# A change to a kernel

A Trainium2 kernel in raw Bass. Each change is traced through the code before it is run; then its result is given, and at the end why.

## The inputs

From the reference program:

~~~python
kernel_name = 'mk_gnn_resnorm_d1_gnn_r8_0db782'
_drawn_inputs = setup_inputs
def setup_inputs(seed: int=0):
    np.random.seed(seed)
    _w = jnp.asarray
    def _rec_inputs():
        import jax
        import jax.numpy as jnp
        _gk = jax.random.key(seed)
        x = -0.0001006 + 1 * jax.random.normal(jax.random.fold_in(_gk, 1), (6250, 96), jnp.float32)
        src = jax.random.randint(jax.random.fold_in(_gk, 2), (100000,), 0, 6250, jnp.int32)
        dst = jax.random.randint(jax.random.fold_in(_gk, 3), (100000,), 0, 6250, jnp.int32)
        _o = jnp.argsort(dst, stable=True)
        src = src[_o]
        dst = dst[_o]
        edge_attr_96 = 5.93493e-05 + 1.00006 * jax.random.normal(jax.random.fold_in(_gk, 11), (100000, 96), jnp.float32)
        return (x, src, dst, edge_attr_96)
    x, src, dst, edge_attr_96 = _rec_inputs()
    def _L0_gnn_setup():
        import jax, jax.numpy as jnp
        import numpy as np
        N_NODES = 6250
        N_EDGES = 100000
        IN_DIM = 96
        NUM_HEADS = 8
        HEAD_DIM = IN_DIM // NUM_HEADS
        key = jax.random.key(seed)
        ks = jax.random.split(key, 11)
        s = 1.0 / np.sqrt(IN_DIM)
        return {'x': jax.random.normal(ks[0], (N_NODES, IN_DIM), dtype=jnp.float32), 'edge_index': jax.random.randint(ks[1], (2, N_EDGES), 0, N_NODES, dtype=jnp.int64), 'edge_attr': jax.random.normal(ks[2], (N_EDGES, IN_DIM), dtype=jnp.float32), 'Wq': jax.random.normal(ks[3], (IN_DIM, IN_DIM), dtype=jnp.float32) * s, 'bq': jax.random.normal(ks[4], (IN_DIM,), dtype=jnp.float32) * s, 'Wk': jax.random.normal(ks[5], (IN_DIM, IN_DIM), dtype=jnp.float32) * s, 'bk': jax.random.normal(ks[6], (IN_DIM,), dtype=jnp.float32) * s, 'We': jax.random.normal(ks[7], (IN_DIM, IN_DIM), dtype=jnp.float32) * s, 'be': jax.random.normal(ks[8], (IN_DIM,), dtype=jnp.float32) * s, 'Wv': jax.random.normal(ks[9], (IN_DIM, IN_DIM), dtype=jnp.float32) * s, 'bv': jax.random.normal(ks[10], (IN_DIM,), dtype=jnp.float32) * s}
    _L0_gnn_all = _L0_gnn_setup()
    _L0_gnn_in = {k: v for k, v in _L0_gnn_all.items() if k in ('Wq', 'bq', 'Wk', 'bk', 'We', 'be', 'Wv', 'bv')}
    del _L0_gnn_all
    return {'x': x, 'src': src, 'dst': dst, 'edge_attr_96': edge_attr_96, 'L0_gnn_Wq': _L0_gnn_in['Wq'], 'L0_gnn_bq': _L0_gnn_in['bq'], 'L0_gnn_Wk': _L0_gnn_in['Wk'], 'L0_gnn_bk': _L0_gnn_in['bk'], 'L0_gnn_We': _L0_gnn_in['We'], 'L0_gnn_be': _L0_gnn_in['be'], 'L0_gnn_Wv': _L0_gnn_in['Wv'], 'L0_gnn_bv': _L0_gnn_in['bv']}
def setup_inputs(seed=0):
    import zlib
    import numpy as np
    out = dict(_drawn_inputs(seed))
    spreads = {}
    factors = {}
    for name, (base, spread) in spreads.items():
        noise = np.random.default_rng([zlib.crc32(name.encode()), seed]).standard_normal(out[name].shape)
        drawn = base * np.exp(spread * noise) if base else spread * noise
        out[name] = jnp.asarray(drawn.astype(out[name].dtype))
    for name, factor in factors.items():
        out[name] = (out[name] * factor).astype(out[name].dtype)
    return out
~~~

## The kernel

This version passes the check below. Parts that the changes do not touch are left out, as marked.

~~~python
import concourse.bass as bass
from concourse import mybir
from contextlib import ExitStack
P = 128
N = 6250
E = 100000
D = 96
H = 8
HD = D // H
DA = D + 1
T = 8
GE = T * P
NB = 96
TAIL_TILES = (8, 4, 2)
NG = NB + len(TAIL_TILES)
NW = -(-N // P)
NR = (NW + 1) * P
ML = D + H
EPS_Z = 1e-6
EPS_LN = 1e-5
U = 8
CLOSE = 2 * U
TABLE_PACE = {2: 6, 3: 14}
TURNS = NB // U
XG = 4
KV_CHUNKS = (4, 6, 10, 10, 8, 6, 4, 2)
Q_CHUNKS = (10, 10, 10, 10, 5, 5)
OT = NW
QB = 5
QW = 42
QR = 3 * QW
PW = 104
LEFT = 20
BG = 4
NBLK = NB // BG + 1
BC = 3
BW = BC * P
BT = 2 * BG
QRING = 4
EAR = 4
RELR = 2 * BG
NX = NR + 4 * P
BLOCK_STEPS = 11
BLOCK_PLACES = {(0, 1): 0, (0, 2): 1, (0, 3): 2, (0, 4): 3, (0, 5): 4, (1, 0): 5, (1, 1): 6, (2, 0): 7, (2, 1): 8, (2, 2): 9,
                (2, 3): 10, (2, 4): 11}
def chunked(sizes):
    return [(sum(sizes[:c]), size) for c, size in enumerate(sizes)]
def lap(r, k, ring):
    return (U // ring) * r + k // ring + 1
def gnn_program(nc, xT, xrows, src, dst_group, dst_tile, eaT, w_node, w_edge, out):
    f32, bf16, i32 = mybir.dt.float32, mybir.dt.bfloat16, mybir.dt.int32
    ALU, ACT, AX = mybir.AluOpType, mybir.ActivationFunctionType, mybir.AxisListType
    kv_table = nc.dram_tensor("kv_table", (NR, 2 * D), f32, kind="Internal").ap()
    q_table = nc.dram_tensor("q_table", (NR, 3 * D), bf16, kind="Internal").ap()
    rel_table = nc.dram_tensor("rel_table", (NG, GE), bf16, kind="Internal").ap()
    range_table = nc.dram_tensor("range_table", (2, NG, 2), f32, kind="Internal").ap()
    acc_table = nc.dram_tensor("acc_table", (NR, ML), f32, kind="Internal").ap()
    ctx = ExitStack()
    with ctx:
        def sb(name, shape, dt):
            return ctx.enter_context(nc.sbuf_tensor(name, shape, dt))
        def ps(name, shape, dt):
            return ctx.enter_context(nc.psum_tensor(name, shape, dt))
        sems = []
        def sem(name):
            sems.append(ctx.enter_context(nc.semaphore(name)))
            return sems[-1]
# ... lines 68 to 100 left out
        node_id = sb("node_id", [P, 1], f32)
        node_row = sb("node_row", [P, P], f32)
        idx = sb("idx", [P, NG * T], i32)
        ea = sb("ea", [DA, EAR, GE], f32)
        qwin = sb("qwin", [P, QRING, 2, D], bf16)
        place = sb("place", [P, 2, T, PW], f32)
        q_rest = place[:].rearrange("p s t c -> p (s t c)")[:, 0:2 * QB * D].rearrange("p (b j d) -> p b j d", b=2, j=QB)
        qke = sb("qke", [P, T, D], f32)
        logit = sb("logit", [P, T * H], f32)
        clipped = sb("clipped", [P, 2, T * H], f32)
        msg = sb("msg", [P, 2, T, ML], f32)
        accT = sb("accT", [ML, 2, BW], f32)
        accs = sb("accs", [QW, ML], f32)
        xb = sb("xb", [P, 2, BC, D], f32)
        xlast = sb("xlast", [P, 1, D], f32)
        yb = sb("yb", [P, BC, D], f32)
        ob = sb("ob", [P, 2, BC, D], f32)
        rzb = sb("rzb", [P, 2, BC, H], f32)
        bn = sb("bn", [P, BC, 6], f32)
        stat = sb("stat", [P, BC, 2], f32)
        spread = sb("spread", [P, 6, BC], f32)
        psE = ps("psE", [P, 2, 512], f32)
        psQ = ps("psQ", [P, 2, 512], f32)
        psA = ps("psA", [P, 512], f32)
        psT = ps("psT", [P, 2, 512], f32)
        psI = ps("psI", [P, 512], f32)
        ps_ids = psI[:, 0:P]
        kv_banks = [psE[:, 0], psE[:, 1], psA[:], psT[:, 0]]
        turn_banks, conv_banks = [psE[:, 1], psT[:, 0], psQ[:, 0], psQ[:, 1]], [psA[:], psT[:, 1]]
        q_banks = [psQ[:, 0], psQ[:, 1], psT[:, 1], psE[:, 0]]
        w_in, we_in, dst_in, ones_set = sem("w_in"), sem("we_in"), sem("dst_in"), sem("ones_set")
        xt_in = [sem(f"xt_in{c}") for c in range(len(KV_CHUNKS))]
        ids_made, ids_up, zero_set = sem("ids_made"), sem("ids_up"), sem("zero_set")
        kv_mm, kv_up, kv_out = sem("kv_mm"), sem("kv_up"), sem("kv_out")
        q_mm, q_hi, q_r, q_mid, q_up = sem("q_mm"), sem("q_hi"), sem("q_r"), sem("q_mid"), sem("q_up")
        q_out = sem("q_out")
        range_up, range_out, range_in = sem("range_up"), sem("range_out"), sem("range_in")
        tables_chain, tables_up, rel_out = sem("tables_chain"), sem("tables_up"), sem("rel_out")
        idx_in, idx_rest_in = sem("idx_in"), sem("idx_rest_in")
        xg_in = [sem(f"xg_in{i}") for i in range(XG)]
        turned, turned_up, conv_mm, conv_up = sem("turned"), sem("turned_up"), sem("conv_mm"), sem("conv_up")
        kv_in = [sem(f"kv_in{i}") for i in range(U)]
        ea_in = [sem(f"ea_in{i}") for i in range(EAR)]
        rel_in = [sem(f"rel_in{i}") for i in range(RELR)]
        qwin_in = [sem(f"qwin_in{i}") for i in range(QRING)]
        block_up, block_turned = sem("block_up"), sem("block_turned")
        xb_in = [sem(f"xb_in{i}") for i in range(2)]
        xlast_in, ob_out = sem("xlast_in"), sem("ob_out")
        block_steps, block_root = sem("block_steps"), sem("block_root")
        stats_seen = sem("stats_seen")
        window_up, acc_out = sem("window_up"), sem("acc_out")
        e_done, q_done, sum_done = sem("e_done"), sem("q_done"), sem("sum_done")
        pick_done, place_done = sem("pick_done"), sem("place_done")
        e_up, qe_done, t_done = sem("e_up"), sem("qe_done"), sem("t_done")
        qke_done, logit_done = sem("qke_done"), sem("logit_done")
        clip_done, msg_done = sem("clip_done"), sem("msg_done")
        wt_done = sem("wt_done")
        last_root = sem("last_root")
        log_done, fin_done = sem("log_done"), sem("fin_done")
        loads_begun, stores_begun = sem("loads_begun"), sem("stores_begun")
        def column(at):
            return max(0, sum(tiles(n) for n in range(at - at % BG, at)) * T - LEFT)
        def tiles(at):
            return TAIL_TILES[at - NB] if at >= NB else T
        def engine_turns(eng, body, unrolled):
            if unrolled:
                for at in range(NG + 1):
                    body(at // U, at % U, at)
                return
            for at in range(2 * U):
                body(at // U, at % U, at)
            with eng.Fori(2, TURNS - 1) as r:
                for k in range(U):
                    body(r, k, 2 * U + k)
            for at in range(NB - U, NG + 1):
                body(at // U, at % U, at)
        def edge_pass(first):
            def load_rel(sp, g, slot):
                sp.dma_start(rel[0:QR, slot],
                             rel_table[bass.ds(g, 1), :].broadcast_to([QR, GE])).then_inc(rel_in[slot], 16)
            def load_ea(sp, g, slot):
                sp.dma_start(ea[0:D, slot].unsqueeze(1),
                             eaT[bass.ds(g, 1)].rearrange("g d e -> d g e")).then_inc(ea_in[slot], 16)
            def window_rows(sp, g, count):
                return nc.values_load_multi_w_load_instructions(
                    qbase_int[0:1, bass.ds(2 * g, 2 * count)], engines=[sp.engine], min_val=0, max_val=NR - QW)[1]
            def load_windows(sp, slot, bases):
                for h in range(2):
                    sp.dma_start(qwin[0:QR, slot, h],
                                 q_table[bass.ds(bases[h], QW), :].rearrange("p (s d) -> (p s) d", s=3)
                                 ).then_inc(qwin_in[slot], 16)
            with nc.Block() as block:
                @block.sync
                def _(sp):
                    if first:
                        sp.dma_start(idx[:, 0:XG * T], src[:, 0:XG * T]).then_inc(idx_in, 16)
                        sp.dma_start(wn[:], w_node).then_inc(w_in, 16)
                        for c, (tile, size) in enumerate(chunked(KV_CHUNKS)):
                            cols = slice(tile * P, (tile + size) * P)
                            sp.dma_start(xt[0:D, cols], xT[:, cols]).then_inc(xt_in[c], 16)
                            if c == 1:
                                sp.dma_start(dstg[:], dst_group).then_inc(dst_in, 16)
                                sp.dma_start(dstp[:], dst_tile).then_inc(dst_in, 16)
                                sp.dma_start(idx[:, XG * T:], src[:, XG * T:]).then_inc(idx_rest_in, 16)
                        sp.dma_start(we[:], w_edge).then_inc(we_in, 16)
                        for c, (tile, size) in enumerate(chunked(KV_CHUNKS)):
# ... lines 207 to 213 left out
                            if c == 2:
                                sp.wait_ge(range_out, 16)
                                sp.dma_start(ranges_all[:].rearrange("p m c -> p (m c)"),
                                             range_table.rearrange("m g h -> (m g h)").unsqueeze(0)
                                             .broadcast_to([P, 4 * NG])).then_inc(range_in, 16)
                    sp.wait_ge(tables_up, 1)
                    sp.dma_start(rel_table, rel_group[:]).then_inc(rel_out, 16)
                    if first:
                        for c, (tile, size) in enumerate(chunked(Q_CHUNKS)):
                            if c == 0:
                                for g in range(EAR):
                                    load_ea(sp, g, g)
                            sp.wait_ge(q_up, (tile + size) // QB)
                            sp.dma_start(q_table[tile * P:(tile + size) * P, :].rearrange("(p t) f -> p t f", p=P),
                                         q_parts[:, tile:tile + size].rearrange("p t s d -> p t (s d)")
# ... lines 229 to 242 left out
                    def load_rows(q, half):
                        base = sp.value_load(block_int[0:1, bass.ds(q, 1)], min_val=0, max_val=NR - P)
                        sp.dma_start(xb[:, half].rearrange("p t d -> p (t d)"),
                                     xrows[bass.ds(base, BW), :].rearrange("(p t) d -> p (t d)", p=P)
                                     ).then_inc(xb_in[half], 16)
                    def store_rows(q, half, at):
                        base = sp.value_load(block_int[0:1, bass.ds(q, 1)], min_val=0, max_val=NR - P)
                        if at >= 3 * BG:
                            sp.wait_ge(ob_out, 16 * q)
                            sp.sem_inc(stores_begun, 1)
                        sp.wait_ge(fin_done, BC * q + BC)
                        sp.dma_start(out[bass.ds(base, BW), :].rearrange("(p t) d -> p (t d)", p=P),
                                     ob[:, half].rearrange("p t d -> p (t d)")).then_inc(ob_out, 16)
                    ahead = []
                    def loads(r, k, at):
# ... lines 258 to 261 left out
                        sp.sem_inc(loads_begun, 1)
                        if j == 0 and at + QRING < NG:
                            ahead[:] = window_rows(sp, g + QRING, min(BG, NG - at - QRING))
                        if at + QRING < NG:
# ... lines 266 to 269 left out
                            load_rel(sp, g + RELR, k % RELR)
                        if not first:
                            return
                        if j == 0 and at < NB:
                            if at >= 2 * BG:
                                sp.wait_ge(block_steps, BLOCK_STEPS * q - 2 * BLOCK_STEPS + 4)
                                sp.sem_inc(stores_begun, 1)
                            load_rows(q, half)
                        if j == 1 and at >= 2 * BG:
                            store_rows(q - 2, half, at)
                    engine_turns(sp, loads, first)
                    if first:
                        base = sp.value_load(block_int[0:1, bass.ds(NBLK - 1, 1)], min_val=0, max_val=NR - P)
                        sp.dma_start(xlast[:, 0], xrows[bass.ds(base, P), :]).then_inc(xlast_in, 16)
                        store_rows(NBLK - 2, (NBLK - 2) % 2, NG)
                        sp.wait_ge(ob_out, 16 * (NBLK - 1))
                        sp.wait_ge(fin_done, BC * (NBLK - 1) + 1)
                        sp.dma_start(out[bass.ds(base, P), :], ob[:, 0, 0]).then_inc(ob_out, 16)
                        sp.wait_ge(ob_out, 16 * NBLK)
                    else:
                        base = sp.value_load(block_int[0:1, bass.ds(0, 1)], min_val=0, max_val=NR - P)
                        sp.wait_ge(window_up, 1)
                        sp.dma_start(acc_table[bass.ds(base, QW), :], accs[:]).then_inc(acc_out, 16)
                        sp.wait_ge(acc_out, 16)
                @block.gpsimd
                def _(pool):
                    if first:
                        nc.gpsimd.iota(node_id[:], pattern=[[0, 1]], base=0, channel_multiplier=1,
                                       allow_small_or_imprecise_dtypes=True).then_inc(ids_made, 1)
                        nc.gpsimd.iota(node_row[:], pattern=[[1, P]], base=0, channel_multiplier=0,
                                       allow_small_or_imprecise_dtypes=True).then_inc(ids_made, 1)
                    def gathers(at):
                        if at >= U:
                            pool.wait_ge(msg_done, at - U + 1)
                        if first and at >= CLOSE:
                            pool.wait_ge(q_done, at - 1)
                        if first and at == 0:
                            pool.wait_ge(idx_in, 16)
                        if first and at in TABLE_PACE:
                            pool.wait_ge(kv_mm, TABLE_PACE[at])
                        if first and at == XG + 1:
                            pool.wait_ge(q_mm, NR // P // QB // 2)
                        if first and at == XG + 2:
                            pool.wait_ge(turned, XG)
                        if first and at == XG + 3:
                            pool.wait_ge(conv_mm, T // 4 * XG)
                        if first and at == XG:
                            pool.wait_ge(idx_rest_in, 16)
                            pool.wait_ge(kv_out, 16 * len(KV_CHUNKS))
                        k = at % U
                        for t in range(tiles(at)):
                            sources = bass.IndirectOffsetOnAxis(ap=idx[:, at * T + t:at * T + t + 1], axis=0)
                            if first and at < XG:
                                pool.indirect_dma_start(xg[:, k, t], None, xrows, sources).then_inc(xg_in[k], 16)
                            else:
                                pool.indirect_dma_start(kv[:, k, t], None, kv_table, sources
                                                        ).then_inc(kv_in[k], 16)
                    for at in range(NG):
                        gathers(at)
                    for s in range(U):
                        groups = len(range(s, NG, U)) - (1 if first and s < XG else 0)
                        missing = (T - TAIL_TILES[s]) if s < len(TAIL_TILES) else 0
                        pool.wait_ge(kv_in[s], 16 * (T * groups - missing))
                    if first:
                        for s in range(XG):
                            pool.wait_ge(xg_in[s], 16 * T)
                    nc.gpsimd.dma_reset()
                @block.tensor
                def _(pe):
                    if first:
                        pe.wait_ge(w_in, 16)
                        pe.wait_ge(ones_set, 1)
                        for c, (tile, size) in enumerate(chunked(KV_CHUNKS)):
                            pe.wait_ge(xt_in[c], 16)
                            nodes = xt[0:DA, tile * P:(tile + size) * P].rearrange("d (p t) -> d t p", t=size)
                            for t in range(0, size, 2):
                                n = (tile + t) // 2
                                if n >= 4:
                                    pe.wait_ge(kv_up, n - 3)
                                for j in range(2):
                                    last = nc.tensor.matmul(kv_banks[n % 4][:, j * 2 * D:(j + 1) * 2 * D],
                                                            nodes[:, t + j], wn[:, 0:2 * D],
                                                            start=True, stop=True)
                                last.then_inc(kv_mm, 1)
                        pe.wait_ge(kv_up, NR // P // 2)
                        for tile, size in chunked(Q_CHUNKS):
                            nodes = xt[0:DA, tile * P:(tile + size) * P].rearrange("d (p t) -> d t p", t=size)
                            for t in range(0, size, QB):
                                n = (tile + t) // QB
                                if n >= 4:
                                    pe.wait_ge(q_r, n - 3)
                                for j in range(QB):
                                    last = nc.tensor.matmul(q_banks[n % 4][:, j * D:(j + 1) * D],
                                                            nodes[:, t + j], wn[:, 2 * D:3 * D],
                                                            start=True, stop=True)
                                last.then_inc(q_mm, 1)
                        pe.wait_ge(we_in, 16)
                        pe.wait_ge(ones_set, 2)
                        pe.wait_ge(q_r, NR // P // QB)
                    def halves_of(at):
                        return [(h, min(GE // 2, tiles(at) * P - h * GE // 2)) for h in range(-(-tiles(at) * 2 // T))]
                    def edge_rows(r, k, at):
                        g = U * r + k
                        pe.wait_ge(ea_in[k % EAR], 16 * lap(r, k, EAR))
                        if at >= 1:
                            pe.wait_ge(qe_done, g)
                        for h, size in halves_of(at):
                            edge = h * GE // 2
                            last = nc.tensor.matmul(
                                psE[0:D, h, 0:size], we[:], ea[:, k % EAR, edge:edge + size], start=True, stop=True)
                        last.then_inc(e_done, 1)
                    def query_rows(r, k, at):
                        g = U * r + k
                        pe.wait_ge(qwin_in[k % QRING], 32 * lap(r, k, QRING))
                        pe.wait_ge(pick_done, g + 1)
                        for h, size in halves_of(at):
                            last = nc.tensor.matmul(
                                psQ[0:D, h, 0:size], qwin[0:QR, k % QRING, h],
                                pick[0:QR, k % 2, h * GE // 2:h * GE // 2 + size], start=True, stop=True)
                        last.then_inc(q_done, 1)
                    def to_rows(r, k, at):
                        g = U * r + k
                        pe.wait_ge(qe_done, g + 1)
                        for t in range(tiles(at)):
                            last = nc.tensor.transpose(psT[:, t % 2, t // 2 * D:(t // 2 + 1) * D],
                                                       qe[0:D, k % 2, t * P:(t + 1) * P], identity[0:D, 0:D])
                        last.then_inc(t_done, 1)
                    def turn_block(q, half, chunks):
                        pe.wait_ge(block_up, q + 1)
                        nodes = accT[:, half, 0:chunks * P].rearrange("f (p t) -> f t p", t=chunks)
                        for t in range(chunks):
                            last = nc.tensor.transpose(psA[:, t * ML:(t + 1) * ML], nodes[:, t], identity[0:ML, 0:ML])
                        last.then_inc(block_turned, 1)
                    def carry_column(q):
                        return nc.values_load_multi_w_load_instructions(
                            carry_int[0:1, bass.ds(q, 1)], engines=[mybir.EngineType.PE],
                            min_val=0, max_val=BW - 1)[1][0]
                    def products(r, k, at):
                        g = U * r + k
                        if first and BG <= at < NG and at % BG == 0:
                            turn_block(U // BG * r + k // BG - 1, 1 - k // BG, BC)
                        if at + 1 < NG:
                            to_rows(r, k + 1, at + 1)
                        if at + 2 < NG:
                            edge_rows(r, k + 2, at + 2)
                            query_rows(r, k + 2, at + 2)
                        if at < NG:
                            s = k % 2
                            if first and at % BG == 0:
                                if at >= BG:
                                    pe.wait_ge(block_steps, BLOCK_STEPS * (U // BG) * r + BLOCK_STEPS * (k // BG - 1) + 3)
                                nc.tensor.matmul(psA[0:ML, 0:BW], blank[:, 0:ML], blank[:], start=True, stop=False)
                                if at >= BG:
                                    nc.tensor.matmul(psA[0:ML, 0:1], identity[0:ML, 0:ML],
                                                     accT[:, 1 - k // BG, bass.ds(carry_column(U // BG * r + k // BG), 1)],
                                                     start=False, stop=False)
                            pe.wait_ge(msg_done, g + 1)
                            for t in range(tiles(at)):
                                if first:
                                    off = column(at)
                                    opens, closes = False, t == tiles(at) - 1 and (at % BG == BG - 1 or at == NG - 1)
                                else:
                                    off = 0
                                    opens, closes = at == 0 and t == 0, at == NG - 1 and t == tiles(at) - 1
                                last = nc.tensor.matmul(psA[0:ML, off:off + PW], msg[:, s, t], place[:, s, t],
                                                        start=opens, stop=closes)
                            last.then_inc(sum_done, 1)
                    if first:
                        pe.wait_ge(ids_up, 2)
                        for n in range(2 * XG):
                            pe.wait_ge(xg_in[n // 2], 16 * T)
                            if n >= 4:
                                pe.wait_ge(turned_up, n - 3)
                            for t in range(4):
                                last = nc.tensor.transpose(turn_banks[n % 4][0:D, t * P:(t + 1) * P],
                                                           xg[:, n // 2, 4 * (n % 2) + t], identity[:])
                            last.then_inc(turned, 1)
                        def convert(g):
                            turned_x = xt[0:DA, g * GE:(g + 1) * GE]
                            for b in range(T // 2):
                                n = T // 2 * g + b
                                if n >= 2:
                                    pe.wait_ge(conv_up, n - 1)
                                for j in range(2):
                                    last = nc.tensor.matmul(conv_banks[n % 2][:, j * 2 * D:(j + 1) * 2 * D],
                                                            turned_x[:, (2 * b + j) * P:(2 * b + j + 1) * P],
                                                            wn[:, 0:2 * D], start=True, stop=True)
                                last.then_inc(conv_mm, 1)
                        pe.wait_ge(turned_up, 2 * XG)
                    edge_rows(0, 0, 0)
                    if first:
# ... lines 461 to 463 left out
                    if first:
                        pe.wait_ge(conv_up, T // 2 * XG)
                    to_rows(0, 0, 0)
                    edge_rows(0, 1, 1)
# ... lines 468 to 471 left out
                    else:
                        pe.wait_ge(block_up, 1)
                        nc.tensor.transpose(psA[0:QW, 0:ML], accT[:, 0, 0:QW], identity[0:ML, 0:ML]
                                            ).then_inc(block_turned, 1)
                @block.scalar
                def _(act):
                    if first:
                        nc.scalar.preload_act_table_set("natural_log_exp_and_others")
                        for n in range(NR // P // 2):
                            act.wait_ge(kv_mm, n + 1)
                            nc.scalar.activation(
                                kv_stage[:, 2 * n:2 * n + 2],
                                kv_banks[n % 4][:, 0:4 * D].rearrange("p (j f) -> p j f", j=2), ACT.Copy
                            ).then_inc(kv_up, 1)
                    if first:
                        def leading(n):
                            act.wait_ge(q_mm, n + 1)
                            nc.scalar.activation(
                                q_parts[:, n * QB:(n + 1) * QB, 0],
                                q_banks[n % 4][:, 0:QB * D].rearrange("p (j f) -> p j f", j=QB), ACT.Copy,
                                scale=float(HD) ** -0.5).then_inc(q_hi, 1)
                        leading(0)
                        for n in range(NR // P // QB):
# ... lines 495 to 499 left out
                    if first:
                        for n in range(2 * XG):
                            act.wait_ge(turned, n + 1)
                            nc.scalar.activation(xt[0:D, n * 4 * P:(n + 1) * 4 * P], turn_banks[n % 4][0:D, :],
                                                 ACT.Copy).then_inc(turned_up, 1)
                    def block_rstd(q, count):
                        act.wait_ge(block_steps, BLOCK_STEPS * q + 7)
                        nc.scalar.activation(spread[:, 1, 0:count], spread[:, 0, 0:count], ACT.Ln).then_inc(log_done, 1)
                        act.wait_ge(log_done, q + 1)
                        nc.scalar.activation(spread[:, 2, 0:count], spread[:, 1, 0:count], ACT.Exp, scale=-0.5
                                             ).then_inc(block_root, 1)
                    def edges_up(r, k, at):
                        g = U * r + k
                        edges = tiles(at) * P
                        act.wait_ge(e_done, g + 1)
                        if at >= 2:
                            act.wait_ge(t_done, g - 1)
                        nc.scalar.activation(qe[0:D, k % 2, 0:edges], psE[0:D].rearrange("d b e -> d (b e)")[:, 0:edges],
                                             ACT.Copy).then_inc(e_up, 1)
                    def weights(r, k, at):
                        g = U * r + k
                        if first and BG <= at < NG and at % BG == 0:
                            act.wait_ge(sum_done, g)
                            nc.scalar.activation(accT[:, 1 - k // BG], psA[0:ML, 0:BW], ACT.Copy).then_inc(block_up, 1)
                        if at < NG:
                            act.wait_ge(clip_done, g + 1)
                            nt = tiles(at)
                            if at >= 2:
                                act.wait_ge(sum_done, g - 1)
                            nc.scalar.activation(msg[:, k % 2, 0:nt, D:ML],
                                                 clipped[:, k % 2, 0:nt * H].rearrange("p (t h) -> p t h", t=nt),
                                                 ACT.Exp).then_inc(wt_done, 1)
                        if at + 2 < NG:
                            edges_up(r, k + 2, at + 2)
                        if first and BG <= at < NG and at % BG == 1:
                            block_rstd(U // BG * r + k // BG - 1, BC)
                    edges_up(0, 0, 0)
                    if first:
                        act.wait_ge(kv_out, 16 * len(KV_CHUNKS))
                        for n in range(T // 2 * XG):
                            act.wait_ge(conv_mm, n + 1)
                            nc.scalar.activation(
                                kv[:, 2 * n // T, 2 * n % T:2 * n % T + 2],
                                conv_banks[n % 2][:, 0:4 * D].rearrange("p (j f) -> p j f", j=2), ACT.Copy
                            ).then_inc(conv_up, 1)
                        act.wait_ge(conv_up, T // 2 * XG)
                    edges_up(0, 1, 1)
                    engine_turns(act, weights, first)
                    if first:
                        act.wait_ge(sum_done, NG)
                        nc.scalar.activation(accT[:, 0, 0:P], psA[0:ML, 0:P], ACT.Copy).then_inc(block_up, 1)
                        block_rstd(NBLK - 1, 1)
                    else:
                        act.wait_ge(sum_done, NG)
                        nc.scalar.activation(accT[:, 0, 0:QW], psA[0:ML, 0:QW], ACT.Copy).then_inc(block_up, 1)
                        act.wait_ge(block_turned, 1)
                        nc.scalar.activation(accs[:], psA[0:QW, 0:ML], ACT.Copy).then_inc(window_up, 1)
                @block.vector
                def _(dve):
                    chained = [0]
                    def link(ins):
                        chained[0] += 1
                        ins.then_inc(tables_chain, 1)
                        dve.wait_ge(tables_chain, chained[0])
                    if first:
                        nc.vector.memset(xt[D:DA, :], 1.0).then_inc(ones_set, 1)
                        dve.wait_ge(ids_made, 2)
                        nc.vector.tensor_copy(ps_ids, node_row[:]).then_inc(ids_up, 1)
                        nc.vector.tensor_scalar(identity[:], node_row[:], node_id[:], None, ALU.is_equal
                                                ).then_inc(ids_up, 1)
                        nc.vector.memset(blank[:], 0.0).then_inc(zero_set, 1)
                        nc.vector.memset(ea[D:DA], 1.0).then_inc(ones_set, 1)
                        dve.wait_ge(dst_in, 32)
                        halves = dstg[:].rearrange("g (h e) -> g h e", h=2)
                        nc.vector.tensor_reduce(ranges[:, 0:2], halves, AX.X, ALU.min)
                        nc.vector.tensor_scalar(third[:, 0:1], node_id[:], 171.0, None, ALU.mult)
                        link(nc.vector.scalar_tensor_tensor(out=dst_masked, in0=dstg[:], scalar=float(N),
                                                            in1=dstg[:], op0=ALU.is_lt, op1=ALU.mult))
                        nc.vector.tensor_scalar(third[:, 1:2], third[:, 0:1], 9, None, ALU.logical_shift_right)
                        link(nc.vector.tensor_reduce(ranges[:, 2:4], dst_masked.rearrange("g (h e) -> g h e", h=2),
# ... lines 580 to 653 left out
                    if first:
                        def remainder(n):
                            dve.wait_ge(q_hi, n + 1)
                            if n >= 2:
                                dve.wait_ge(q_up, n - 1)
                            nc.vector.scalar_tensor_tensor(
                                out=q_rest[:, n % 2],
                                in0=q_banks[n % 4][:, 0:QB * D].rearrange("p (j f) -> p j f", j=QB),
                                scalar=float(HD) ** -0.5, in1=q_parts[:, n * QB:(n + 1) * QB, 0],
                                op0=ALU.mult, op1=ALU.subtract).then_inc(q_r, 1)
                        remainder(0)
                        for n in range(NR // P // QB):
                            if n + 1 < NR // P // QB:
                                remainder(n + 1)
                            dve.wait_ge(q_mid, n + 1)
                            nc.vector.tensor_tensor(q_parts[:, n * QB:(n + 1) * QB, 2], q_rest[:, n % 2],
                                                    q_parts[:, n * QB:(n + 1) * QB, 1],
                                                    ALU.subtract).then_inc(q_up, 1)
                    def make_pick(r, k, at):
                        g = U * r + k
                        dve.wait_ge(rel_in[k % RELR], 16 * lap(r, k, RELR))
                        if at >= 2:
                            dve.wait_ge(q_done, g - 1)
                        nc.vector.tensor_scalar(pick[0:QR, k % 2], rel[0:QR, k % RELR], query_id[0:QR], None,
                                                ALU.is_equal).then_inc(pick_done, 1)
                    def make_place(r, k, at):
                        g = U * r + k
                        nt = tiles(at)
                        if at >= 2:
                            dve.wait_ge(sum_done, g - 1)
                        nc.vector.tensor_tensor(
                            place[:, k % 2, 0:nt], ps_ids[:, 0:PW].unsqueeze(1).broadcast_to([P, nt, PW]),
                            rel_tile[:, bass.ds(g * T, nt)].unsqueeze(2).broadcast_to([P, nt, PW]),
                            ALU.is_equal).then_inc(place_done, 1)
                    def make_qe(r, k, at):
                        g = U * r + k
                        edges = tiles(at) * P
                        dve.wait_ge(q_done, g + 1)
                        dve.wait_ge(e_up, g + 1)
                        nc.vector.tensor_tensor(
                            qe[0:D, k % 2, 0:edges], psQ[0:D].rearrange("d b e -> d (b e)")[:, 0:edges],
                            qe[0:D, k % 2, 0:edges], ALU.mult).then_inc(qe_done, 1)
                    def block_step(n, q, half, count, rows_in, lap_of_rows):
                        if n == 0:
                            dve.wait_ge(block_turned, q + 1)
                        elif n < BLOCK_STEPS:
                            dve.wait_ge(block_steps, BLOCK_STEPS * q + n)
                        sums = psA[:, 0:count * ML].rearrange("p (t f) -> p t f", t=count)
                        y, held, rz = yb[:, 0:count], slice(0, count), rzb[:, :, 0:count]
                        if n == 0:
                            last = nc.vector.tensor_scalar(rz[:, 0], sums[:, :, D:ML], EPS_Z, None, ALU.add)
# ... lines 705 to 738 left out
                        else:
                            dve.wait_ge(block_steps, BLOCK_STEPS * q + BLOCK_STEPS)
                            for t in range(count):
                                nc.vector.tensor_scalar(ob[:, half, t], yb[:, t], stat[:, t, 0:1], spread[:, 5, t:t + 1],
                                                        ALU.subtract, ALU.mult).then_inc(fin_done, 1)
                    def arithmetic(r, k, at):
                        if at == NG:
# ... lines 746 to 748 left out
                        nt = tiles(at)
                        def between(place):
                            step = BLOCK_PLACES.get((at % BG, place))
                            if not first or at < BG or step is None:
                                return
                            if step == BLOCK_STEPS and at >= 3 * BG:
                                dve.wait_ge(ob_out, 16 * (U // BG) * r + 16 * (k // BG) - 32)
                            block_step(step, U // BG * r + k // BG - 1, 1 - k // BG, BC, xb_in[1 - k // BG], r + k // BG)
# ... lines 757 to 759 left out
                        else:
                            fills = r if first and k < XG else r + 1
                            dve.wait_ge(kv_in[k], 16 * (T * fills - (T - nt)))
                        by_bank = dict(b=2, t=nt // 2)
                        nc.vector.tensor_tensor(
                            qke[:, 0:nt].rearrange("p (t b) d -> p b t d", **by_bank),
                            psT[:, :, 0:nt // 2 * D].rearrange("p b (t d) -> p b t d", d=D),
                            kv[:, k, 0:nt, 0:D].rearrange("p (t b) d -> p b t d", **by_bank),
                            ALU.mult).then_inc(qke_done, 1)
                        if 0 < at < NG - 1:
                            make_qe(r, k + 1, at + 1)
                        between(0)
                        dve.wait_ge(qke_done, g + 1)
                        nc.vector.tensor_reduce(logit[:, 0:nt * H],
                                                qke[:, 0:nt].rearrange("p t (h d) -> p (t h) d", h=H), AX.X, ALU.add).then_inc(logit_done, 1)
                        between(1)
                        if at >= 2:
                            dve.wait_ge(wt_done, g - 1)
                        dve.wait_ge(logit_done, g + 1)
                        nc.vector.tensor_scalar(clipped[:, s, 0:nt * H], logit[:, 0:nt * H], -5.0, 5.0, ALU.max,
                                                ALU.min).then_inc(clip_done, 1)
                        between(2)
                        if at + 1 < NG:
                            make_place(r, k + 1, at + 1)
                        between(3)
                        if at >= 2:
                            dve.wait_ge(sum_done, g - 1)
                        dve.wait_ge(wt_done, g + 1)
                        nc.vector.tensor_tensor(
                            msg[:, s, 0:nt, 0:D].rearrange("p t (h d) -> p t h d", h=H),
                            kv[:, k, 0:nt, D:2 * D].rearrange("p t (h d) -> p t h d", h=H),
                            msg[:, s, 0:nt, D:ML].unsqueeze(3).broadcast_to([P, nt, H, HD]), ALU.mult).then_inc(msg_done, 1)
                        between(4)
                        if at == 0:
                            make_qe(r, k + 1, at + 1)
                        if at + 3 < NG:
                            make_pick(r, k + 3, at + 3)
                        between(5)
                    for g in range(2):
                        make_pick(0, g, g)
                    make_place(0, 0, 0)
                    make_qe(0, 0, 0)
                    make_pick(0, 2, 2)
                    engine_turns(dve, arithmetic, first)
                    if first:
                        for n in range(BLOCK_STEPS + 1):
                            block_step(n, NBLK - 1, 0, 1, xlast_in, 1)
        def next_pass():
            nc.all_engine_barrier(sems_to_clear=range(sems[0].num, sems[-1].num + 1))
        def all_outputs():
# ... lines 810 to 817 left out
            with nc.Block() as block:
                @block.sync
                def _(sp):
                    sp.dma_start(hsum, acc_table[0:NW * P, :].rearrange("(p t) f -> p t f", p=P)).then_inc(w_in, 16)
                    sp.dma_start(xr, xrows[0:NW * P, :].rearrange("(p t) f -> p t f", p=P)).then_inc(we_in, 16)
                    sp.wait_ge(fin_done, 1)
                    sp.dma_start(out[0:NW * P, :].rearrange("(p t) f -> p t f", p=P), y).then_inc(kv_out, 16)
                    sp.wait_ge(kv_out, 16)
                @block.scalar
                def _(act):
                    act.wait_ge(log_done, 1)
                    nc.scalar.activation(y2, y, ACT.Square).then_inc(last_root, 1)
                    act.wait_ge(log_done, 2)
                    nc.scalar.activation(st[:, 3], st[:, 2], ACT.Sqrt).then_inc(last_root, 1)
                @block.vector
                def _(dve):
                    chained = [0]
                    def link(ins):
                        chained[0] += 1
                        ins.then_inc(tables_chain, 1)
                        dve.wait_ge(tables_chain, chained[0])
# ... lines 839 to 856 left out
                    nc.vector.tensor_tensor(y, y, st[:, 4].unsqueeze(2).broadcast_to([P, OT, D]),
                                            ALU.mult).then_inc(fin_done, 1)
        dst_stats = sb("dst_stats", [P, 5, OT], f32)
        edge_pass(True)
# ... lines 861 to 867 left out
def kernel(x, src, dst, edge_attr_96, L0_gnn_Wq, L0_gnn_bq, L0_gnn_Wk, L0_gnn_bk, L0_gnn_We, L0_gnn_be,
# ... lines 869 to 900 left out
    args = [nc.dram_tensor(n, a.shape, mybir.dt.from_np(a.dtype), kind="ExternalInput").ap()
            for n, a in arrays.items()]
    out = nc.dram_tensor("out", (NX, D), mybir.dt.float32, kind="ExternalOutput").ap()
# ... lines 904 to 907 left out
~~~

## The check

Each version is built for the chip and then run in the instruction-level simulator with its race detector on. The run must end, and the outputs must be finite and agree with the reference within bounds. A version can fail by a data race, a semaphore race, a deadlock, NaN or inf, wrong values, a read of memory that it has not written, or a refusal by the build. The simulator fills memory that was never written with NaN and refuses most reads of bytes that still belong to an earlier tile.

## Change 1, to the kernel above

~~~diff
--- before.py
+++ after.py
@@ -113,7 +113,6 @@
         accs = sb("accs", [QW, ML], f32)
         xb = sb("xb", [P, 2, BC, D], f32)
         xlast = sb("xlast", [P, 1, D], f32)
-        yb = sb("yb", [P, BC, D], f32)
         ob = sb("ob", [P, 2, BC, D], f32)
         rzb = sb("rzb", [P, 2, BC, H], f32)
         bn = sb("bn", [P, BC, 6], f32)
@@ -124,7 +123,9 @@
         psA = ps("psA", [P, 512], f32)
         psT = ps("psT", [P, 2, 512], f32)
         psI = ps("psI", [P, 512], f32)
-        ps_ids = psI[:, 0:P]
+        ps_ids = psI[:, 0:PW]
+        weight = psI[:, PW:PW + T * H]
+        yb = psI[:, PW + T * H:PW + T * H + BC * D].rearrange("p (t d) -> p t d", t=BC)
         kv_banks = [psE[:, 0], psE[:, 1], psA[:], psT[:, 0]]
         turn_banks, conv_banks = [psE[:, 1], psT[:, 0], psQ[:, 0], psQ[:, 1]], [psA[:], psT[:, 1]]
         q_banks = [psQ[:, 0], psQ[:, 1], psT[:, 1], psE[:, 0]]
@@ -154,7 +155,7 @@
         e_up, qe_done, t_done = sem("e_up"), sem("qe_done"), sem("t_done")
         qke_done, logit_done = sem("qke_done"), sem("logit_done")
         clip_done, msg_done = sem("clip_done"), sem("msg_done")
-        wt_done = sem("wt_done")
+        wt_done, z_done = sem("wt_done"), sem("z_done")
         last_root = sem("last_root")
         log_done, fin_done = sem("log_done"), sem("fin_done")
         loads_begun, stores_begun = sem("loads_begun"), sem("stores_begun")
@@ -423,6 +424,7 @@
                                     nc.tensor.matmul(psA[0:ML, 0:1], identity[0:ML, 0:ML],
                                                      accT[:, 1 - k // BG, bass.ds(carry_column(U // BG * r + k // BG), 1)],
                                                      start=False, stop=False)
+                            pe.wait_ge(z_done, g + 1)
                             pe.wait_ge(msg_done, g + 1)
                             for t in range(tiles(at)):
                                 if first:
@@ -526,9 +528,11 @@
                             nt = tiles(at)
                             if at >= 2:
                                 act.wait_ge(sum_done, g - 1)
+                            nc.scalar.activation(weight[:, 0:nt * H], clipped[:, k % 2, 0:nt * H],
+                                                 ACT.Exp).then_inc(wt_done, 1)
                             nc.scalar.activation(msg[:, k % 2, 0:nt, D:ML],
                                                  clipped[:, k % 2, 0:nt * H].rearrange("p (t h) -> p t h", t=nt),
-                                                 ACT.Exp).then_inc(wt_done, 1)
+                                                 ACT.Exp).then_inc(z_done, 1)
                         if at + 2 < NG:
                             edges_up(r, k + 2, at + 2)
                         if first and BG <= at < NG and at % BG == 1:
@@ -564,7 +568,7 @@
                     if first:
                         nc.vector.memset(xt[D:DA, :], 1.0).then_inc(ones_set, 1)
                         dve.wait_ge(ids_made, 2)
-                        nc.vector.tensor_copy(ps_ids, node_row[:]).then_inc(ids_up, 1)
+                        nc.vector.tensor_copy(ps_ids, node_row[:, 0:PW]).then_inc(ids_up, 1)
                         nc.vector.tensor_scalar(identity[:], node_row[:], node_id[:], None, ALU.is_equal
                                                 ).then_inc(ids_up, 1)
                         nc.vector.memset(blank[:], 0.0).then_inc(zero_set, 1)
@@ -682,7 +686,7 @@
                         if at >= 2:
                             dve.wait_ge(sum_done, g - 1)
                         nc.vector.tensor_tensor(
-                            place[:, k % 2, 0:nt], ps_ids[:, 0:PW].unsqueeze(1).broadcast_to([P, nt, PW]),
+                            place[:, k % 2, 0:nt], ps_ids.unsqueeze(1).broadcast_to([P, nt, PW]),
                             rel_tile[:, bass.ds(g * T, nt)].unsqueeze(2).broadcast_to([P, nt, PW]),
                             ALU.is_equal).then_inc(place_done, 1)
                     def make_qe(r, k, at):
@@ -774,7 +778,7 @@
                                                 qke[:, 0:nt].rearrange("p t (h d) -> p (t h) d", h=H), AX.X, ALU.add).then_inc(logit_done, 1)
                         between(1)
                         if at >= 2:
-                            dve.wait_ge(wt_done, g - 1)
+                            dve.wait_ge(z_done, g - 1)
                         dve.wait_ge(logit_done, g + 1)
                         nc.vector.tensor_scalar(clipped[:, s, 0:nt * H], logit[:, 0:nt * H], -5.0, 5.0, ALU.max,
                                                 ALU.min).then_inc(clip_done, 1)
@@ -788,7 +792,8 @@
                         nc.vector.tensor_tensor(
                             msg[:, s, 0:nt, 0:D].rearrange("p t (h d) -> p t h d", h=H),
                             kv[:, k, 0:nt, D:2 * D].rearrange("p t (h d) -> p t h d", h=H),
-                            msg[:, s, 0:nt, D:ML].unsqueeze(3).broadcast_to([P, nt, H, HD]), ALU.mult).then_inc(msg_done, 1)
+                            weight[:, 0:nt * H].rearrange("p (t h) -> p t h", t=nt).unsqueeze(3)
+                            .broadcast_to([P, nt, H, HD]), ALU.mult).then_inc(msg_done, 1)
                         between(4)
                         if at == 0:
                             make_qe(r, k + 1, at + 1)
~~~

### Trace

1. The diff, hunk by hunk.
   - `yb` leaves SBUF (BC*D = 288 fp32 a partition).
   - `ps_ids` shrinks to `psI[:, 0:PW]`. `weight` is `psI[:, PW:PW + T * H]`. `yb` becomes the next 288 columns of `psI`.
   - `z_done` is a new semaphore.
   - PE `products` gains `pe.wait_ge(z_done, g + 1)` before the message matmuls.
   - Scalar `weights` first writes Exp into `weight` with `wt_done`, then Exp into `msg[..., D:ML]` with `z_done`.
   - The setup copy into `ps_ids` takes 104 columns.
   - `make_place` reads `ps_ids` whole.
   - The clip waits on `z_done`.
   - The message multiply reads `weight` instead of `msg[..., D:ML]`.

2. Layout of `psI`. It is `[P, 512]` fp32, one 2 KiB bank. `ps_ids` takes columns 0 to 103, `weight` 104 to 167, and `yb` 168 to 455. The end is 456 of 512 columns, so everything fits. All three parts share one bank and all four quadrants. SBUF only shrinks.

3. Is 104 columns of `ps_ids` enough? The printed reader is `make_place`, which used `ps_ids[:, 0:PW]` already. `identity` is built from `node_row`, which stays 128 wide in SBUF. The copy has source and destination of 104 each, so this closes.

4. Are the operands legal? The message multiply reads `kv` from SBUF and `weight` from PSUM, so only one tensor input comes from PSUM, within the limit the Trainium skill gives for VectorE in "PSUM — Partial Sum Buffer". `ob` is computed from `yb` in PSUM with `stat` and `spread` in SBUF. `weight` is fp32, written by ScalarE, which may write 4-byte elements. GpSimd and DMA touch neither name in the printed lines. Most `block_step` operands stand in left-out lines; nothing is guessed about them.

5. Is `weight` written before it is read? At g=0 the Exp waits for `clip_done` 1 and increments `wt_done` to 1; the multiply has `dve.wait_ge(wt_done, g + 1)`, that is 1. For a tail group with nt=2, Exp writes 16 columns and the multiply reads `weight[:, 0:nt * H]`, also 16. The view `(t h)` matches the order of `clipped`. The values equal those formerly in `msg[..., D:ML]`.

6. `weight` has a single slot: can Exp of g+1 overwrite what the multiply of g reads? Exp of g=1 waits for `clip_done` 2. That clip follows the multiply of g=0 on the VectorE queue, and its own wait on `logit_done` 2 covers a reduce behind the multiply as well. The same holds at g=50 and at g=98. VectorE is strict FIFO, and the later clip completes after the multiply. No byte of `weight` is exposed.

7. `clipped` and `msg`. Clip g=2 rewrites slot 0 and waits for `z_done` 1, the second Exp of g=0, behind the first one on the ScalarE queue. Both readers are done. The second Exp writes columns D:ML of `msg` after `sum_done` g-1; PE reads all columns after `z_done` g+1 and `msg_done` g+1. Both halves are covered. `z_done` gets one increment per group and is made by `sem`, so `next_pass` clears it with the range.

8. Can the new waits cycle? The first Exp waits for the clip of g and the sum of g-2. The clip of g waits for the second Exp of g-2. PE at g waits for the second Exp of g, which depends on nothing that PE issues after that wait. No cycle arises.

9. Which engines now use the `psI` bank? Before the change the printed accesses are the VectorE copy and the VectorE reads in `make_place`: a single engine. Now ScalarE writes it through `weight`. Can a VectorE access of `psI` run at the same time as that Exp?

10. Trip at=0. VectorE issues the clip with `clip_done` 1, then `between(2)` does nothing because at < BG, then `make_place(r, k + 1, at + 1)`. That call has at=1, so its `if at >= 2` wait is absent. It reads columns 0 to 103 of `psI` over 8 × 104 = 832 elements a partition. ScalarE, released by the same `clip_done` 1, issues Exp into columns 104 to 167. VectorE waits for `wt_done` 1 only later, ahead of the message multiply. Nothing orders the read and the write.

11. Trip at=50. The clip sets `clip_done` 51; the Exp for g=50 waits for that and `sum_done` 49. `make_place` for g=51 waits for `sum_done` 50, which is the sum of group 49 and has no link to the Exp of group 50. Both become ready around the same moment, unordered again. Trip at=97 repeats it with `make_place` for group 98. The final trip, at=98, has no `make_place`, since `at + 1 < NG` fails.

12. Does the disjointness of the columns save it? The Trainium skill, in "PSUM — Partial Sum Buffer", says that ScalarE and VectorE on one bank and quadrant at once raise `PSUM_COLLISION`, disjoint columns and reads included. Here the bank is one and all 128 partitions are used by both. The two accesses are a bank conflict.

13. Does `yb` add to this? Steps placed at (2, 0) to (3, 0) run in `between(2)`, `between(3)` and so on. `between(2)` lies between clip and the `wt_done` wait, so any step there that touches `yb` meets the same Exp. Which steps do is in left-out lines. This would add to the conflict of step 10 and is not needed for it.

14. Other banks, for comparison: `psA` passes from PE to ScalarE by `sum_done`, back by `block_up`, and to VectorE by `block_turned`; `psE` and `psQ` pass by `e_done`, `e_up`, `q_done` and `qe_done`. Each is handed over by semaphore. Only `psI` is now shared by two engines without such a handover.

15. Weighing. Values, bytes, counts, space and semaphore order all hold. The fault is the ScalarE write of `weight` against the VectorE read of `ps_ids` in one bank, unordered from the first group on, with an 832-element read beside a write released by the same increment. The forecast is a bank conflict reported as a data race. The remaining doubt is whether the detector judges by bank or only by bytes.

Verdict before the run: it fails with a data race (chance of passing: 14 in 100).

### Result

The version failed with a data race.

~~~text
PsumBankConflict: PSUM bank conflict (core 0): Activation WRITE(psI) and the earlier DVE READ(psI) both use PSUM bank 7, partitions 0-31, and nothing orders them: the earlier instruction is DVE instruction #79 and engine Activation is only synchronized with DVE instructions through #78.
Prior Instruction I-11180 : DVE TensorTensor out=[dt.float32@place_set+832:[[1664, 128], [1, 832]]] in=[dt.float32@psI_set:[[512, 128], [0, 8], [1, 104]], dt.bfloat16@rel_tile_set+8:[[792, 128], [1, 8], [0, 104]]] op=AluOpType.is_equal  update:S[place_done]++1
Current Instruction I-10207 : ACT Activation wait:S[clip_done]>=1 out=[dt.float32@psI_set+104:[[512, 128], [1, 64]]] in=[dt.float32@clipped_set:[[128, 128], [1, 64]], 0, 1, 0] func=ActivationFunctionType.Exp  update:S[wt_done]++1
~~~

## Trying a fix

Step 10 found it: VectorE #79 is `make_place` reading `ps_ids`, and the Activation Exp of `weight` follows only `clip_done` 1, hence #78. The clip must follow every possible `psI` use before the message multiply, including `between(2)` and `between(3)`, likely `yb` writers.

~~~diff
--- before.py
+++ after.py
@@ -781,10 +781,10 @@
                             dve.wait_ge(z_done, g - 1)
                         dve.wait_ge(logit_done, g + 1)
-                        nc.vector.tensor_scalar(clipped[:, s, 0:nt * H], logit[:, 0:nt * H], -5.0, 5.0, ALU.max,
-                                                ALU.min).then_inc(clip_done, 1)
                         between(2)
                         if at + 1 < NG:
                             make_place(r, k + 1, at + 1)
                         between(3)
+                        nc.vector.tensor_scalar(clipped[:, s, 0:nt * H], logit[:, 0:nt * H], -5.0, 5.0, ALU.max,
+                                                ALU.min).then_inc(clip_done, 1)
                         if at >= 2:
                             dve.wait_ge(sum_done, g - 1)
~~~

`clip_done` now follows `make_place` and both block steps, and the next VectorE use of `psI` after the Exp waits for `wt_done`. Counts and space stay unchanged. `make_place` needs only the sums of earlier groups, and printed block waits do not need the current clip, so no cycle appears. The remaining risk is a left-out block step that takes two PSUM inputs, or a hidden use of `ps_ids` or `yb`. Chance of passing: 84 in 100.

The patched version passed the check.

The pass confirms that with `clip_done` after `make_place`, `between(2)` and `between(3)`, the check finds no conflict; the patched version was not run on a chip. The fault is cured, and `weight` and `yb` stay in PSUM. Given up is the overlap of both Exps with these calls. "Must follow" is too strong: a wait of the first Exp on `place_done` would order `make_place` too. That block steps there write `yb` is a guess at left-out lines.

## Why change 1 failed

The deciding rule is the Trainium skill's, in "PSUM — Partial Sum Buffer": two engines on one bank and quadrant at once collide, disjoint columns included. In the kernel before the change, every printed `psI` access was on VectorE, and the Exp in `weights` wrote only `msg[..., D:ML]` in SBUF.

A chip would be harmed when the two overlap: `PSUM_COLLISION`, with wrong data in the VectorE read. The same page reports that a write colliding only with a read landed intact. Not run on a chip.

The trace in hindsight. The forecast was right. Step 10 decided it, and step 12 supplied the bank rule.

Step 13 is false where it says "Steps placed at (2, 0) to (3, 0) run in `between(2)`, `between(3)` and so on". `BLOCK_PLACES` is keyed by `at % BG` and place, so (2, 0) runs in `between(0)`, and no (3, 0) exists. `between(2)` runs steps 1 and 9, and `between(3)` runs steps 2 and 10. Whether those touch `yb` rests on left-out lines. The patched version keeps `yb` in `psI` and runs all four before the clip, so its pass does not tell which of them needed the order.

The result settles the doubt in step 15: the detector judges by bank and partitions, not by bytes alone.

To carry over. When a change places a new buffer in a PSUM bank that another engine already uses, check each cross-engine pair of accesses that share a 32-partition quadrant of that bank for a semaphore order, even where the columns are disjoint, and whether either side reads or writes.
